# A change to a kernel

A Trainium2 kernel in raw Bass. Each change is traced through the code before it is run; then its result is given, and at the end why.

## The inputs

From the reference program:

~~~python
kernel_name = 'mk_xattn_ffn_d2_seqx_r4_5add20'
~~~

The reference program's inputs, by name, type and shape:

~~~text
x: float32 [4, 512, 256]
ctx_1024: float32 [4, 512, 256]
L0_xattn_W_diff: float32 [256, 256]
L0_xattn_b_diff: float32 [256]
L0_xattn_ln_g: float32 [256]
L0_xattn_ln_b: float32 [256]
L0_xattn_W1: float32 [1024, 256]
L0_xattn_b1: float32 [1024]
L0_xattn_W2: float32 [256, 1024]
L0_xattn_b2: float32 [256]
L0_ffn_W_in: float32 [256, 256]
L0_ffn_b_in: float32 [256]
L0_ffn_W_gate: float32 [256, 8]
L0_ffn_b_gate: float32 [8]
L0_ffn_W1: float32 [8, 256, 1024]
L0_ffn_b1: float32 [8, 1024]
L0_ffn_W2: float32 [8, 1024, 256]
L0_ffn_b2: float32 [8, 256]
L0_ffn_W_out: float32 [256, 256]
L0_ffn_b_out: float32 [256]
L1_xattn_Wq: float32 [256, 256]
L1_xattn_bq: float32 [256]
L1_xattn_Wk: float32 [256, 256]
L1_xattn_bk: float32 [256]
L1_xattn_Wv: float32 [256, 256]
L1_xattn_bv: float32 [256]
L1_xattn_Wo: float32 [256, 256]
L1_xattn_bo: float32 [256]
L1_ffn_w_red: float32 [256, 16]
L1_ffn_wg: float32 [8, 16]
L1_ffn_W1: float32 [8, 256, 512]
L1_ffn_b1: float32 [8, 512]
L1_ffn_W2: float32 [8, 512, 256]
L1_ffn_b2: float32 [8, 256]
~~~

## The kernel

This version passes the check below. Parts that the changes do not touch are left out, as marked.

~~~python
import numpy as np
import concourse.bass as bass
from concourse import mybir
from contextlib import ExitStack
from itertools import islice
F32 = mybir.dt.float32
F32R = mybir.dt.float32r
F16 = mybir.dt.float16
I32 = mybir.dt.int32
U32 = mybir.dt.uint32
ALU = mybir.AluOpType
ACT = mybir.ActivationFunctionType
AX = mybir.AxisListType
NB, TB, P, D = 4, 4, 128, 256
NT = NB * TB
S = 512
# ... lines 17 to 22 left out
NH, HD = 16, 16
WS = 64.0
# ... lines 25 to 31 stand in the diff
    def wait_ge(self, sem, value):
        if value > self.seen.get(sem.name, 0):
            self.eng.wait_ge(sem, value)
            self.seen[sem.name] = value
class Steps:
    def __init__(self, sem):
        self.sem, self.n, self.last = sem, {}, None
# ... lines 39 to 44 left out
        self.ap, self.full, self.out = ap, full, out
        self.mm, self.ev, self.before = (full, use), (out, use), (out, use - 1)
class Ring:
# ... lines 48 to 50 left out
    def take(self):
        n, i = divmod(self.at, len(self.banks))
        self.at += 1
        return Bank(*self.banks[i], self.base[i] + n + 1)
    def skip(self, n):
        self.at += n
    def rest(self, w):
        assert self.at == self.total, (self.at, self.total)
        for i, (_, _, out) in enumerate(self.banks):
            w.wait_ge(out, self.base[i] + (self.at + len(self.banks) - 1 - i) // len(self.banks))
def weave(*gens):
    gens = [g for g in gens if g is not None]
    while gens:
        for g in list(gens):
            if next(g, gens) is gens:
                gens.remove(g)
def beside(main, *sides, drain=True):
    due = [0.0] * len(sides)
    for _ in main:
        for i, (side, rate) in enumerate(sides):
            due[i] += rate
            while due[i] >= 1:
                due[i] -= 1
                next(side, None)
    for side, _ in sides:
        weave(side if drain else None)
def pause(n):
    for _ in range(n):
        yield
# ... lines 80 to 82 left out
def nothing():
    return iter(())
# ... lines 85 to 95 left out
def build(nc, a, out):
    ctx = ExitStack()
    with ctx:
        sems = {}
        def sem(name):
            if name not in sems:
                sems[name] = ctx.enter_context(nc.semaphore("s_" + name))
            return sems[name]
        b0 = nc.sbuf_base + (-nc.sbuf_base) % 64
        PZ = Zone(nc, b0, 40 * K)
# ... lines 106 to 109 left out
        X = PZ("X", 128, NT, D)
# ... lines 111 to 121 left out
        Wqkv = PZ("Wqkv", 128, 4, 2, D)
        wred, wg8 = PZ("wred", 128, 2, 16), PZ("wg8", 8, 16)
        pp, b1m = PZ("pp", 128, 16), PZ("b1m", 128, 64)
# ... lines 125 to 161 left out
        XN = FZ("XN", 128, 4, D)
# ... lines 163 to 212 left out
        AT = Zone(nc, MZ.start, 128 * K)
        QS = [AT(f"QS{i}", 128, 8, S, dt=F32R) for i in range(3)]
        KS = [AT(f"KS{i}", 128, 8, S, dt=F32R) for i in range(2)]
        VA = [AT(f"VA{i}", 128, 4, NH, 32) for i in range(2)]
        EZ = Split2(Zone(nc, WA.start, 18 * K), Zone(nc, SZ.start, 16 * K))
        EX = [EZ(f"EX{i}", 128, 2, S) for i in range(8)]
# ... lines 219 to 222 left out
        QHL = [AT("QHL0", 128, 2, S, dt=F32R)]
        CX = AT("CX", 128, 4, D)
        QHL.append(nc.alloc_sbuf_tensor_at("QHL1", [128, 2, S], F32R, offset=AT.at))
        XQ = AT("XQ", 128, 4, D)
        XTR = AT("XTR", 128, 2, S)
        last_zone = AT.at
        MTR = nc.alloc_sbuf_tensor_at("MTR", [128, S], F32R, offset=MT_off)
        AZ = Zone(nc, SZ.start + 16 * K, 3 * K)
        MXB = [AZ(f"MX{i}", 128, 4, NH) for i in range(2)]
# ... lines 232 to 248 left out
        XT1 = nc.alloc_sbuf_tensor_at("XT1", [128, 2, S], F32, offset=QHL_off)
        XR1 = nc.alloc_sbuf_tensor_at("XR1", [16, S], F32, offset=MT_off)
        EZ1 = Split2(Zone(nc, WA.start, 18 * K), Zone(nc, SZ.start, 16 * K))
        b2m1 = EZ1("b2m1", 128, E * D)
        E1 = Experts(1, [MZ.start + 32 * K, MZ.start + 48 * K, MZ.start + 64 * K, last_zone], 4, N1, ACT.Gelu, b1m1, b2m1, tei1, EZ1)
# ... lines 254 to 260 stand in the diff
        ring_of, uses = {}, {}
# ... lines 262 to 269 stand in the diff
                uses[BANK[i]] = uses.get(BANK[i], 0) + (total + len(ids) - 1 - k) // len(ids)
        def ring(name):
            return Ring(bank_ap, sem, *ring_of[name])
# ... lines 273 to 292 left out
        def q_loaded(b):
# ... lines 294 to 300 stand in the diff
            yield from pause(1 + 2 * len(splits[tag][0]))
        def order(p):
# ... lines 303 to 312 left out
            beside(h0, (kvs, 1.0), drain=False)
# ... lines 314 to 322 left out
            beside(p["mlp"](NB - 1), (p["moe_pre"](NB - 2), 1.0), (sp1, 1.4), drain=False)
            p["mlp_done"]()
            beside(p["moe_pre"](NB - 1), (sp1, 1.4), drain=False)
# ... lines 326 to 336 left out
            weave(mix[0])
            p["norms"]([0])
# ... lines 339 to 346 stand in the diff
            tails = {}
            for b in range(NB):
# ... lines 349 to 351 left out
                if last:
# ... lines 353 to 359 stand in the diff
                        1.1 if b else 1.6))
# ... lines 361 to 367 left out
            weave(down)
            p["experts"](E1, True)
            p["finish"]()
# ... lines 371 to 377 stand in the diff
            def start():
                load("ident", ident[:, :], a["ident"])
                load("x0", X[:, 0:4, :], xv[0])
# ... lines 381 to 414 left out
            def split(tag):
                chunks, ring = splits[tag]
# ... lines 417 to 443 left out
            def experts(M, deep):
# ... lines 445 to 454 left out
                def store(j):
                    for s in range(SUB):
                        w.wait_ge(*eD.take().ev)
# ... lines 458 to 467 left out
                    store(M.n - 1)
# ... lines 469 to 481 stand in the diff
                                r0 = 64 * j + 16 * g
                                load(f"qs{b % 2}", QS[b % 3][r0:r0 + 16, 2 * i + c, :].bitcast(F32),
                                     QHL[c][64 * j + i:64 * j + 64:4, x, :].bitcast(F32))
                    yield from pause(GAP)
            def load_half(b, half):
                sl = slice(4 * half, 4 * half + 4)
# ... lines 488 to 494 stand in the diff
                    for g, x in enumerate((0, 1, 0)):
                        r0 = 64 * j + 16 * g
                        load(f"ks{b % 2}{half}", KS[b % 2][r0:r0 + 16, sl, :].bitcast(F32), sv[j, x][:, sl])
            def load_v(b):
                w.wait_ge(sem("d_vw"), 16 * (b + 1))
                if b >= 2:
                    w.wait_ge(bO.banks[0][2], bO.base[0] + 4 * (b - 1))
                load(f"va{b % 2}", VA[b % 2][:, :, :, :], vd[b])
                yield
            def clear(i):
# ... lines 505 to 510 left out
                weave(load_v(i))
            def maxima(b, ahead=None):
                for half in range(2):
# ... lines 514 to 526 stand in the diff
                load("we", wg8[:, :], a["L1_ffn_wg"])
# ... lines 528 to 550 stand in the diff
                load("b2", b2m1[:, :], a["L1_ffn_b2"].rearrange("e d -> (e d)").partition_broadcast(128))
            def finish():
                for t in range(3, NT, 4):
                    w.wait_ge(sem("x4"), t // 4 + 1)
                    load("out", ov[:, t - 3:t + 1, :], X[:, t - 3:t + 1, :])
                w.wait_ge(sem("d_out"), n["out"])
            order(dict(start=start, kv_load=kv_load, loads1=loads1, loads2=loads2, pre=pre, s_exp=lambda b: pause(4), rest=lambda b: pause(8),
# ... lines 558 to 569 stand in the diff
                w.wait_ge(*k.before)
                for i, t in enumerate(tiles):
                    ins = pe.transpose(k.ap[0:t.shape[1], i * 128:(i + 1) * 128], t, ident[:, :])
                ins.then_inc(k.full, 1)
                return k
# ... lines 575 to 595 left out
            def rest(b):
                w.wait_ge(*et[b].ev)
                w.wait_ge(sem("d_wa"), 16)
                w.wait_ge(sem("neg"), 2)
                us = []
                for t in range(4):
                    k = Y.take()
                    w.wait_ge(*k.before)
                    for mc in range(4):
                        ins = pe.matmul(k.ap[:, 0:D + 1], ET[b % 2][:, mc, t * 128:(t + 1) * 128], CT[b % 2][:, mc, :], start=mc == 0, stop=mc == 3)
                    ins.then_inc(k.full, 1)
                    us.append(k)
                    if t % 2 == 1:
                        yield
                        for tt in (t - 1, t):
                            kt = T.take()
                            w.wait_ge(*kt.before)
                            w.wait_ge(*us[tt].ev)
                            for c in range(2):
                                ins = pe.transpose(kt.ap[:, c * 128:(c + 1) * 128], UB[tt % 2][:, c * 128:(c + 1) * 128], ident[:, :])
                            ins.then_inc(kt.full, 1)
                            ky = Y.take()
                            w.wait_ge(*ky.before)
                            w.wait_ge(*kt.ev)
                            for c in range(2):
                                ins = pe.matmul(ky.ap[:, 0:D], UT[tt % 2][:, c, :], WdT[:, c, :], start=c == 0, stop=c == 1)
                            ins.then_inc(ky.full, 1)
                            yield
                yield
                w.wait_ge(sem("z"), b + 1)
                for c in range(2):
                    transpose4(T, [UZ[:, t, c * 128:(c + 1) * 128] for t in range(4)])
                yield
            def mlp(b):
# ... lines 630 to 632 left out
                for hc in range(8):
# ... lines 634 to 639 left out
                    ins.then_inc(k.full, 1)
                    yield
                w.wait_ge(*lo_token("a"))
                for t in range(4):
                    k = Y.take()
                    w.wait_ge(*k.before)
# ... lines 646 to 650 left out
                    ins.then_inc(k.full, 1)
                    yield
                yield
            def project(r, src, wi, c):
# ... lines 655 to 661 stand in the diff
                w.wait_ge(sem("d_wc"), 16)
# ... lines 663 to 665 left out
                for t in range(4):
                    k = Y.take()
                    w.wait_ge(*k.before)
                    for kk in range(2):
                        ins = pe.matmul(k.ap[:, 0:D], KVC[b % 2][:, kk, t * 128:(t + 1) * 128], Wqkv[:, 2, kk, :], start=kk == 0, stop=kk == 1)
                    ins.then_inc(k.full, 1)
                    yield
            def moe_pre(b):
# ... lines 674 to 676 left out
                for c in range(2):
                    kx = transpose4(T, [XN[:, t, c * 128:(c + 1) * 128] for t in range(4)])
# ... lines 679 to 681 left out
                for t in range(4):
# ... lines 683 to 686 left out
                    ins.then_inc(kh.full, 1)
                    if t % 2:
                        yield
                w.wait_ge(*kh.ev)
                for c in range(2):
                    kx = transpose4(T, [XN[:, t, c * 128:(c + 1) * 128] for t in range(4)])
                yield from pause(2)
                w.wait_ge(*kx.ev)
                k = Y.take()
                w.wait_ge(*k.before)
# ... lines 697 to 699 left out
                ins.then_inc(k.full, 1)
# ... lines 701 to 707 stand in the diff
                m2 = r.M[:, :, :].rearrange("p t e -> p (t e)")
                w.wait_ge(*k1.before)
                w.wait_ge(*k2.before)
                w.wait_ge(sem("ones"), 1)
                w.wait_ge(sem(f"onehot{r.L}"), 1)
                pe.matmul(k1.ap[:, 0:128], U[:, :], m2, start=True, stop=True).then_inc(k1.full, 1)
# ... lines 714 to 720 stand in the diff
                def load(j):
                    k = eX.take()
                    w.wait_ge(*k.before)
# ... lines 724 to 729 left out
                    ins.then_inc(k.full, 1)
# ... lines 731 to 778 left out
            def combine(b):
# ... lines 780 to 784 left out
                w.wait_ge(*k.ev)
                for t in range(4):
                    k = cY.take()
                    w.wait_ge(*k.before)
                    for c in range(2):
                        ins = pe.matmul(k.ap[:, 0:D], MT[b % 2][:, c, t * 128:(t + 1) * 128], Wout[:, c, :], start=c == 0, stop=c == 1)
                    ins.then_inc(k.full, 1)
                    if t % 2:
                        yield
            def qprep(b):
# ... lines 795 to 826 stand in the diff
                    g, kc = divmod(q, 4)
                    if kc == 0:
                        box["o"] = o.take()
# ... lines 830 to 837 stand in the diff
                    ins.then_inc(box["o"].full if kc == 3 else sem("av"), 1)
                    if kc == 3:
                        box[g] = box["o"]
                def norm(g, r):
                    w.wait_ge(*box[g].ev)
                    k = r.take()
                    w.wait_ge(*k.before)
                    for t in range(4):
                        ins = pe.transpose(k.ap[:, t * 128:(t + 1) * 128], OS[g % 2][:, t * 128:(t + 1) * 128], ident[:, :])
                    ins.then_inc(k.full, 1)
                    return k
                w.wait_ge(sem(f"d_one{b % 2}"), 32)
# ... lines 850 to 872 stand in the diff
                    k = norm(3, r)
                    yield from pause(GAP + 1)
                    w.wait_ge(*k.ev)
# ... lines 876 to 880 left out
                    for t in range(4):
                        k = r.take()
                        w.wait_ge(*k.before)
                        for c in range(2):
                            w.wait_ge(*ks[c].ev)
                            ins = pe.matmul(k.ap[:, 0:D], XTR[:, c, t * 128:(t + 1) * 128], Wqkv[:, 3, c, :], start=c == 0, stop=c == 1)
# ... lines 887 to 895 stand in the diff
            def gate(b):
# ... lines 897 to 914 stand in the diff
                ins.then_inc(k.full, 1)
                yield
                yield from pause(GAP)
# ... lines 918 to 930 stand in the diff
                act.activation(dst, view(k.ap), f, **kw).then_inc(k.out, 1)
            def pre(b):
# ... lines 933 to 945 left out
                for src, dst, o in ((TQ, LQ, 0), (TC, LC, 4)):
                    for t in range(4):
                        ins = act.activation(dst[:, t, :], src[:, t, :], ACT.Ln, scale=rr8[i][:, 8 + o + t:9 + o + t],
                                             bias=rr8[i][:, 16 + o + t:17 + o + t])
# ... lines 950 to 961 left out
            def rest(b):
                for t in range(4):
                    Y.take()
                    if t % 2 == 1:
                        yield
                        for tt in (t - 1, t):
                            read_out(T, UT[tt % 2][:, :, :], view=lambda x: x[:, 0:256].rearrange("p (c n) -> p c n", c=2))
                            Y.take()
                            yield
                yield
                T.skip(2)
                yield
# ... lines 974 to 1038 left out
            def experts(M, deep):
# ... lines 1040 to 1043 left out
                for j in range(M.n):
                    reg = act.value_load(M.te[1][0:1, j:j + 1].bitcast(I32), min_val=0, max_val=(E - 1) * hc_n)
                    for g in range(hc_n // 2):
# ... lines 1047 to 1050 left out
                        for h2 in range(2):
                            ins = act.activation(M.m32[x % 2][:, h2, :], k.ap[:, h2 * TOK:(h2 + 1) * TOK], M.func,
                                                 bias=M.b1[:, bass.ds(reg + 2 * g + h2, 1)], scale=1.0 / WS)
# ... lines 1054 to 1057 left out
            def combine(b):
                yield
                for t in range(4):
# ... lines 1061 to 1063 left out
                    act.activation(MO[b % 2][:, t, :], GB[tt][:, 0, :], ACT.Copy, scale=ww[:, 0, tt:tt + 1]).then_inc(sem("mo_a"), 1)
# ... lines 1065 to 1070 left out
            def qprep(b):
# ... lines 1072 to 1076 left out
                for t in range(4):
                    ins = act.activation(XQ[:, t, :], X[:, 4 * b + t, :], ACT.Identity, scale=nt[:, at + t:at + t + 1], bias=sh[:, at + t:at + t + 1])
# ... lines 1079 to 1116 stand in the diff
                    r.skip(1)
                    yield from pause(GAP + 1)
                    for c in range(2):
# ... lines 1120 to 1126 stand in the diff
                        yield from pause(2)
                tails[b] = tail()
            def gate(b):
                yield from pause(GAP)
# ... lines 1131 to 1156 stand in the diff
                v.tensor_single_scalar(i1.bitcast(I32), x.bitcast(I32), 1, ALU.logical_shift_right).then_inc(*c.up("v"))
                v.tensor_scalar(hv, x, -0.5, None, ALU.mult, ALU.bypass)
                w.wait_ge(*c.last)
                v.tensor_scalar(y.bitcast(I32), i1.bitcast(I32), -1.0, float(0x5f3759df), ALU.mult, ALU.add).then_inc(*c.up("v"))
                for _ in range(3):
                    w.wait_ge(*c.last)
                    v.tensor_tensor(t1, y, hv, ALU.mult).then_inc(*c.up("v"))
                    w.wait_ge(*c.last)
                    v.tensor_tensor(t1, t1, y, ALU.mult).then_inc(*c.up("v"))
                    w.wait_ge(*c.last)
                    v.scalar_tensor_tensor(out=y, in0=t1, scalar=1.5, in1=y, op0=ALU.add, op1=ALU.mult).then_inc(*c.up("v"))
# ... lines 1168 to 1228 left out
            def rest(b):
# ... lines 1230 to 1476 left out
            def combine(b):
# ... lines 1478 to 1487 left out
                for t in range(4):
                    k = cY.take()
                    w.wait_ge(*k.mm)
                    v.tensor_tensor(X[:, 4 * b + t, :], k.ap[:, 0:D], X[:, 4 * b + t, :], ALU.add).then_inc(k.out, 1)
# ... lines 1492 to 1495 left out
            def norms(bs):
# ... lines 1497 to 1499 left out
                for i, (m, r) in enumerate(sc):
                    ins = v.scalar_tensor_tensor(out=sh[:, i:i + 1], in0=m, scalar=-1.0, in1=r, op0=ALU.mult, op1=ALU.mult)
                ins.then_inc(*c.up("ln3"))
# ... lines 1503 to 1540 stand in the diff
                                    ALU.mult).then_inc(k.out, 1)
# ... lines 1542 to 1551 stand in the diff
                    yield from pause(GAP + 1)
                    for cc in range(2):
                        k = r.take()
                        if cc and b == NB - 1:
                            w.wait_ge(*k.mm)
                            v.tensor_copy(XTR[:, cc, :], k.ap).then_inc(k.out, 1)
                        yield from pause(GAP)
                    w.wait_ge(sem("xbo"), b + 1)
                    for t in range(4):
                        k = r.take()
                        w.wait_ge(*k.mm)
                        v.tensor_tensor(X[:, 4 * b + t, :], k.ap[:, 0:D], X[:, 4 * b + t, :], ALU.add).then_inc(k.out, 1)
# ... lines 1564 to 1566 left out
            def wg_norm():
                w.wait_ge(sem("d_we"), 3 * 16)
                v.tensor_tensor(wgt[:, 0:16], wg8[:, :], wg8[:, :], ALU.mult).then_inc(*c.up("v"))
                w.wait_ge(*c.last)
                v.tensor_reduce(wgt[:, 16:17], wgt[:, 0:16], AX.X, ALU.add).then_inc(*c.up("v"))
                rsqrt(wgt[:, 16:17], 1, wgt[:, 20:24], parts=E)
                w.wait_ge(*c.last)
                v.tensor_tensor(wgt[:, 17:18], wgt[:, 16:17], wgt[:, 20:21], ALU.mult).then_inc(*c.up("v"))
                w.wait_ge(*c.last)
                v.tensor_scalar(wgt[:, 17:18], wgt[:, 17:18], 1e-4, None, ALU.max, ALU.bypass).then_inc(*c.up("v"))
                w.wait_ge(*c.last)
# ... lines 1578 to 1584 stand in the diff
                sc = ln_stats([X[:, 4 * b + t, :] for t in range(4)], lng1[b % 2], [x3_done[4 * b + t] for t in range(4)])
                w.wait_ge(*q_loaded(NB - 1))
                w.wait_ge(sem("x_lo1"), b)
                for t in range(4):
                    ins = v.tensor_scalar(XQ[:, t, :], X[:, 4 * b + t, :], *sc[t], ALU.subtract, ALU.mult)
# ... lines 1590 to 1601 stand in the diff
                w.wait_ge(*k.ev)
# ... lines 1603 to 1615 left out
                        ins.then_inc(*c.up("x4"))
# ... lines 1617 to 1623 stand in the diff
            Sx, Y = ring("S"), ring("Y")
# ... lines 1625 to 1639 left out
            def rest(b):
                for _ in range(2):
                    Y.skip(2)
                    yield
                    for _ in range(2):
                        Y.skip(1)
                        yield
                q = Q[b % 3]
                w.wait_ge(sem("z"), b + 1)
                pool.tensor_tensor(q[:, :, :], q[:, :, :], b2a.unsqueeze(1).to_broadcast([128, 4, D]), ALU.add).then_inc(sem("fb"), 1)
                yield
                w.wait_ge(sem("h_hi"), b + 1)
                zc = UZ[:, :, :].rearrange("p t (c n) -> p c t n", c=2)
                hi, lo = (HT[b % 2][:, i, :, :].rearrange("p c (t n) -> p c t n", t=4) for i in range(2))
                for c in range(2):
                    ins = pool.tensor_tensor(lo[:, c], zc[:, c], hi[:, c], ALU.subtract)
                ins.then_inc(sem("h_lo"), 1)
                yield
# ... lines 1658 to 1715 left out
            def qprep(b):
# ... lines 1717 to 1722 left out
            def attend(b, tails):
                tails[b] = pause(24)
                yield from pause(64)
            def gate(b):
# ... lines 1727 to 1729 left out
                pool.tensor_tensor(hs[:, :, D:2 * D], XQ[:, :, :], hs[:, :, 0:D], ALU.subtract).then_inc(sem("x_lo1"), 1)
# ... lines 1731 to 1735 left out
                    gather(E1.obuf, pi1, 0, t, GB1[t][:, :])
# ... lines 1737 to 1743 stand in the diff
        block.gpsimd(pool_program)
# ... lines 1745 to 1747 left out
def layouts(v):
# ... lines 1749 to 1765 left out
    pp = np.zeros((128, 16), f)
# ... lines 1767 to 1799 left out
~~~

## The check

Each version is built for the chip and then run in the instruction-level simulator with its race detector on. The run must end, and the outputs must be finite and agree with the reference within bounds. A version can fail by a data race, a semaphore race, a deadlock, NaN or inf, wrong values, a read of memory that it has not written, or a refusal by the build. The simulator fills memory that was never written with NaN and refuses most reads of bytes that still belong to an earlier tile.

## Change 1, to the kernel above

~~~diff
--- before.py
+++ after.py
@@ -25,7 +25,7 @@
 K = 1024
 CH = 1024
 GAP, MP, QR = 3, 5, 3
-BANK = {i: i for i in range(8)} | {"p4": 4, "p6": 6}
+BANK = {i: i for i in range(8)} | {"p0": 0, "p2": 2}
 class Waits:
     def __init__(self, eng):
         self.eng, self.seen = eng, {}
@@ -254,7 +254,7 @@
         GB1 = [nc.alloc_sbuf_tensor_at(f"GB1_{i}", [128, D], F32, offset=MZ.start + i * K) for i in range(NT)]
         PB = [ctx.enter_context(nc.psum_tensor(f"pb{i}", [128, 1024], F32)) for i in range(4)]
         bank_ap = {i: PB[i // 2][:, i % 2 * 512:i % 2 * 512 + 512] for i in range(8)}
-        bank_ap |= {"p4": PB[2][:, :], "p6": PB[3][:, :]}
+        bank_ap |= {"p0": PB[0][:, :], "p2": PB[1][:, :]}
         xv = a["x"].rearrange("b (t p) d -> b p t d", p=128)
         cv = a["ctx_1024"].rearrange("b (t p) d -> b p t d", p=128)
         ov = out.rearrange("b (t p) d -> p (b t) d", p=128)
@@ -262,8 +262,7 @@
         for name, ids, total in (
                 ("T", [0, 1], 14 * NB), ("S", [2, 3, 4], 14 * NB), ("Y", [5, 6, 7], 21 * NB + 2),
                 ("eX0", [0, 1], N0), ("eU0", [2, 3, 4], 4 * N0), ("eD0", [5, 6, 7], SUB * N0), ("cT", [4, 5], 2 * NB), ("cY", [6, 7], 4 * NB),
-                ("X", [0], 6 * NB + 10 * (NB - 1) + 3), ("M1", [1, 2, 3], 32), ("M", [2, 3], 32 + 64 * (NB - 1) + 1 + 4 * NB),
-                ("S2", ["p4", "p6"], 32 * NB), ("o", [1], 4 * NB), ("R", [0, 4, 5, 6, 7], 7 + 2),
+                ("M", ["p0", "p2"], (32 + 2 + 4 + 3 + 4) * NB + 7 * (NB - 1) + 1), ("S2", [4, 5, 6], 64 * NB), ("o", [7], 4 * NB), ("R", [4, 5, 6, 7], 7 + 2),
                 ("eX1", [0, 1], N1), ("eU1", [2, 3, 4], 2 * N1), ("eD1", [5, 6, 7], SUB * N1)):
             ring_of[name] = ids, [uses.get(BANK[i], 0) for i in ids], total
             for k, i in enumerate(ids):
@@ -294,7 +293,7 @@
             return sem(f"d_qs{b % 2}"), 768 * (b // 2 + 1)
         def av_token(m):
             n = m // 2
-            return (sem("mm_1"), ring_of["o"][1][0] + n // 4 + 1) if n % 4 == 3 else (sem("av"), n // 4 * 3 + n % 4 + 1)
+            return (sem("mm_7"), ring_of["o"][1][0] + n // 4 + 1) if n % 4 == 3 else (sem("av"), n // 4 * 3 + n % 4 + 1)
         def nop(*_):
             return iter(())
         def skip_split(tag):
@@ -339,8 +338,8 @@
             beside(chain(*mix[1:]), (p["qprep"](0), QR))
             p["norms"]([1, 2, 3])
             m0 = p["maxima"](0)
-            weave(islice(m0, 33))
-            p["attend_begin"]()
+            beside(islice(m0, 40), (p["qprep"](1), 1.0))
+            p["attend_loads"]()
             def gates(bs):
                 for b in bs:
                     yield from p["gate"](b)
@@ -353,7 +352,6 @@
                     p["wg_norm"]()
                 beside(p["attend"](b, tails),
                        (chain(tails[b - 1] if b else nothing(), p["load_v"](b + 1) if 1 <= b < NB - 1 else nothing(),
-                              p["qprep"](1) if b == 0 else nothing(),
                               p["qprep"](b + 2) if b + 2 < NB else nothing(),
                               p["split"]("n") if last else nothing()), 1.0 if b else 1.3),
                        (gates(range(NB - 1)) if last else chain(nothing() if b else m0, p["maxima"](b + 1, b + 2 if b + 2 < NB else None)),
@@ -371,7 +369,7 @@
         def sync_program(sync):
             w = Waits(sync)
             n = {}
-            bO, X0, S2, s2 = ring("o"), ring("X"), ring("S2"), []
+            bO, M, S2, s2 = ring("o"), ring("M"), ring("S2"), []
             def load(name, o, i):
                 n[name] = n.get(name, 0) + 16
                 return sync.dma_start(o, i).then_inc(sem("d_" + name), 16)
@@ -469,13 +467,13 @@
             def qprep(b):
                 yield from pause(5)
                 for c in range(2):
-                    X0.take()
+                    M.take()
                     yield from pause(GAP)
                 for c in range(2):
-                    w.wait_ge(*X0.take().ev)
+                    w.wait_ge(*M.take().ev)
                     if b == 3:
-                        w.wait_ge(*s2[30].ev)
-                        w.wait_ge(*s2[31].ev)
+                        for k in s2[61:64]:
+                            w.wait_ge(*k.ev)
                     for j in range(2):
                         for g, x in enumerate((0, 0, 1)):
                             for i in range(4):
@@ -488,7 +486,7 @@
                 for c in range(2):
                     w.wait_ge(sem(f"d_kw{c}"), 16 * (b + 1))
                 if b >= 2:
-                    for k in s2[32 * (b - 2) + 16 * half + 14:32 * (b - 2) + 16 * half + 16]:
+                    for k in s2[64 * (b - 2) + 32 * half + 29:64 * (b - 2) + 32 * half + 32]:
                         w.wait_ge(*k.ev)
                 sv = kd[b].rearrange("q (j r b) c n -> j q r (b c) n", j=2, r=16)
                 for j in range(2):
@@ -514,13 +512,16 @@
                     for t in range(4):
                         if ahead is not None and (half, t) == (1, 3):
                             load_half(ahead, 0)
-                        yield from pause(8)
-                    w.wait_ge(*X0.take().ev)
+                        for _ in range(4):
+                            M.skip(1)
+                            yield
+                            yield
+                    w.wait_ge(*M.take().ev)
                     for h in range(8):
                         r0 = 64 * (h % 2) + 48
                         load("qm", QS[b % 3][r0:r0 + 1, 4 * half + h // 2, :].bitcast(F32), MTR[h:h + 1, :].bitcast(F32))
                     yield
-            def attend_begin():
+            def attend_loads():
                 w.wait_ge(sem("xo"), NB)
                 load("we", b1m1[:, :], a["b1m1"])
                 load("we", wred[:, :, :], a["wred"])
@@ -528,23 +529,28 @@
             def attend(b, tails):
                 def tail():
                     yield from pause(4)
-                    X0.skip(1)
+                    M.skip(1)
                     yield from pause(GAP + 1)
                     for c in range(2):
-                        X0.take()
+                        M.take()
                         yield from pause(GAP)
                     for t in range(4):
-                        X0.take()
+                        M.take()
                         yield from pause(2)
                 for n in range(32):
-                    s2.append(S2.take())
+                    s2.extend([S2.take(), S2.take()])
                     yield
                     if n in (12, 20, 28):
-                        X0.skip(1)
+                        M.skip(1)
                     yield
                 tails[b] = tail() if b < NB - 1 else pause(24)
             def gate(b):
-                yield from pause(3 * GAP + 1 + GAP + 1 + GAP)
+                yield from pause(GAP)
+                for n in (GAP, GAP, GAP + 1):
+                    M.skip(1)
+                    yield from pause(n)
+                M.skip(1)
+                yield from pause(GAP + 1)
             def attend_done():
                 w.wait_ge(*lo_token("n"))
                 w.wait_ge(bO.banks[0][2], bO.base[0] + 4 * NB)
@@ -558,12 +564,12 @@
                        mlp=lambda b: pause(13), kv=kv, split=split, moe_pre=lambda b: pause(12), kv_done=nop, zero_rows=zero_rows,
                        stage1_done=stage1_done, mlp_done=mlp_done, route=nop, route_done=nop, experts=experts, combine_begin=nop,
                        combine=lambda b: pause(6), clear=clear, norms=nop, qprep=qprep, load_half=load_half,
-                       load_v=load_v, maxima=maxima, attend_begin=attend_begin, attend=attend, wg_norm=nop, gate=gate,
+                       load_v=load_v, maxima=maxima, attend_loads=attend_loads, attend=attend, wg_norm=lambda: M.skip(1), gate=gate,
                        attend_done=attend_done, finish=finish))
         def tensor_program(pe):
             w = Waits(pe)
-            T, Sx, Y, X0, M1 = ring("T"), ring("S"), ring("Y"), ring("X"), ring("M1")
-            o, cT, cY, M2, S2, R = ring("o"), ring("cT"), ring("cY"), ring("M"), ring("S2"), ring("R")
+            T, Sx, Y, psum_m = ring("T"), ring("S"), ring("Y"), ring("M")
+            o, cT, cY, S2, R = ring("o"), ring("cT"), ring("cY"), ring("S2"), ring("R")
             et, lt = {}, {}
             def transpose4(r, tiles):
                 k = r.take()
@@ -655,7 +661,7 @@
                 k = r.take()
                 w.wait_ge(*k.before)
                 for kk in range(2):
-                    ins = pe.matmul(k.ap, Wqkv[:, wi, kk, c * 128:(c + 1) * 128], src[:, kk, :], start=kk == 0, stop=kk == 1)
+                    ins = pe.matmul(k.ap[:, 0:S], Wqkv[:, wi, kk, c * 128:(c + 1) * 128], src[:, kk, :], start=kk == 0, stop=kk == 1)
                 ins.then_inc(k.full, 1)
             def kv(b):
                 w.wait_ge(sem(f"d_ctt{b % 2}"), 16 * (b // 2 + 1))
@@ -701,7 +707,7 @@
                 yield
             def route(r):
                 if r is R1:
-                    for x in (S2, X0, o):
+                    for x in (S2, o):
                         x.rest(w)
                 y = Y if r is R0 else R
                 k1, k2 = y.take(), y.take()
@@ -714,7 +720,7 @@
                 pe.matmul(k2.ap[:, 0:128], ones[:, :], m2, start=True, stop=True).then_inc(k2.full, 1)
             def experts(M, deep):
                 L, hc_n = M.L, M.hc
-                for x in (T, Sx, Y) if L == 0 else (R, M2):
+                for x in (T, Sx, Y) if L == 0 else (R, psum_m):
                     x.rest(w)
                 eX, eU, eD = ring(f"eX{L}"), ring(f"eU{L}"), ring(f"eD{L}")
                 regs = {}
@@ -795,32 +801,30 @@
                 yield from pause(5)
                 w.wait_ge(sem("xq"), b + 1)
                 for c in range(2):
-                    k = transpose4(X0, [XQ[:, t, c * 128:(c + 1) * 128] for t in range(4)])
+                    k = transpose4(psum_m, [XQ[:, t, c * 128:(c + 1) * 128] for t in range(4)])
                     yield from pause(GAP)
                 w.wait_ge(sem("d_wd"), 16)
                 w.wait_ge(*k.ev)
                 for c in range(2):
-                    project(X0, XTR, 0, c)
+                    project(psum_m, XTR, 0, c)
                     yield from pause(GAP)
             def maxima(b, ahead=None):
                 for half in range(2):
                     w.wait_ge(*q_loaded(b))
                     w.wait_ge(sem(f"d_ks{b % 2}{half}"), 96 * (b // 2 + 1))
                     for t in range(4):
-                        for h in range(8 * half, 8 * half + 8):
-                            s, r0 = h // 2, h % 2 * 64
-                            k = max_ring[0].take()
+                        for s in range(4 * half, 4 * half + 4):
+                            k = psum_m.take()
                             w.wait_ge(*k.before)
-                            pe.matmul(k.ap, QS[b % 3][r0:r0 + 48, s, t * 128:(t + 1) * 128], KS[b % 2][r0:r0 + 48, s, :],
-                                      start=True, stop=True).then_inc(k.full, 1)
+                            for j in range(2):
+                                ins = pe.matmul(k.ap[:, j * S:(j + 1) * S], QS[b % 3][64 * j:64 * j + 48, s, t * 128:(t + 1) * 128],
+                                                KS[b % 2][64 * j:64 * j + 48, s, :], start=True, stop=True)
+                            ins.then_inc(k.full, 1)
+                            yield
                             yield
                     w.wait_ge(*k.ev)
-                    transpose4(X0, [MXB[b % 2][:, t, 8 * half:8 * half + 8] for t in range(4)])
-                    yield
-            max_ring = [M1]
-            def attend_begin():
-                M1.rest(w)
-                max_ring[0] = M2
+                    transpose4(psum_m, [MXB[b % 2][:, t, 8 * half:8 * half + 8] for t in range(4)])
+                    yield
             def attend(b, tails):
                 box = {}
                 def av(q):
@@ -830,8 +834,8 @@
                         w.wait_ge(*box["o"].before)
                         w.wait_ge(sem(f"d_va{b % 2}"), 16 * (b // 2 + 1))
                     m = 32 * b + 2 * q
-                    w.wait_ge(*exps[m].ev)
-                    w.wait_ge(*exps[m + 1].ev)
+                    for k in exps[2 * m:2 * m + 4]:
+                        w.wait_ge(*k.ev)
                     for i in range(4):
                         ins = pe.matmul(box["o"].ap[32 * i:32 * i + 32, :], VA[b % 2][:, kc, 4 * g + i, :], EX[(m + i // 2) % len(EX)][:, i % 2, :],
                                         start=kc == 0, stop=kc == 3)
@@ -850,23 +854,22 @@
                 for n in range(32):
                     g, kc, s = n // 8, n % 8 // 2, n // 8 * 2 + n % 2
                     w.wait_ge(sem("d_qm"), 128 * (2 * b + g // 2 + 1))
-                    k = exps[32 * b + n] = S2.take()
-                    w.wait_ge(*k.before)
                     for j in range(2):
-                        ins = pe.matmul(k.ap[:, j * S:(j + 1) * S], KS[b % 2][64 * j:64 * j + 49, s, kc * 128:(kc + 1) * 128],
-                                        QS[b % 3][64 * j:64 * j + 49, s, :], start=True, stop=True)
-                    ins.then_inc(k.full, 1)
+                        k = S2.take()
+                        w.wait_ge(*k.before)
+                        pe.matmul(k.ap, KS[b % 2][64 * j:64 * j + 49, s, kc * 128:(kc + 1) * 128], QS[b % 3][64 * j:64 * j + 49, s, :],
+                                  start=True, stop=True).then_inc(k.full, 1)
+                        exps.append(k)
                     yield
                     if n in (12, 20, 28):
-                        norm((n - 12) // 8, X0)
+                        norm((n - 12) // 8, psum_m)
                     if n % 2 and n >= 3:
                         av((n - 3) // 2)
                     yield
                 if b == NB - 1:
-                    X0.rest(w)
                     S2.rest(w)
                 def tail():
-                    r = R if b == NB - 1 else X0
+                    r = R if b == NB - 1 else psum_m
                     av(15)
                     yield
                     yield from pause(3)
@@ -887,9 +890,9 @@
                         ins.then_inc(k.full, 1)
                         yield from pause(2)
                 tails[b] = tail()
-            exps = {}
+            exps = []
             def wg_norm():
-                k = M2.take()
+                k = psum_m.take()
                 w.wait_ge(*k.before)
                 w.wait_ge(sem("wgn"), 1)
                 pe.transpose(k.ap[0:16, 0:E], wgt[:, 32:48], ident[0:E, 0:E]).then_inc(k.full, 1)
@@ -897,18 +900,18 @@
                 yield from pause(GAP)
                 w.wait_ge(sem("xg"), b + 1)
                 for c in range(2):
-                    kx = transpose4(M2, [XQ[:, t, c * 128:(c + 1) * 128] for t in range(4)])
+                    kx = transpose4(psum_m, [XQ[:, t, c * 128:(c + 1) * 128] for t in range(4)])
                     yield from pause(GAP)
                 w.wait_ge(*kx.ev)
-                k = M2.take()
+                k = psum_m.take()
                 w.wait_ge(*k.before)
                 for c in range(2):
-                    ins = pe.matmul(k.ap[0:16, :], wred[:, c, :], XT1[:, c, :], start=c == 0, stop=c == 1)
+                    ins = pe.matmul(k.ap[0:16, 0:S], wred[:, c, :], XT1[:, c, :], start=c == 0, stop=c == 1)
                 ins.then_inc(k.full, 1)
                 yield
                 yield from pause(GAP)
                 w.wait_ge(*k.ev)
-                k = M2.take()
+                k = psum_m.take()
                 w.wait_ge(*k.before)
                 for t in range(4):
                     ins = pe.matmul(k.ap[:, t * E:(t + 1) * E], XR1[:, t * 128:(t + 1) * 128], wgT[:, :], start=True, stop=True)
@@ -918,13 +921,14 @@
             order(dict(start=nop, kv_load=nop, loads1=nop, loads2=nop, pre=pre, s_exp=s_exp, rest=rest, mlp=mlp, kv=kv, split=skip_split,
                        moe_pre=moe_pre, kv_done=nop, zero_rows=nop, stage1_done=nop, mlp_done=nop, route=route, route_done=nop, experts=experts,
                        combine_begin=nop, combine=combine, clear=nop, norms=nop, qprep=qprep, load_half=nop,
-                       load_v=lambda b: pause(1), maxima=maxima, attend_begin=attend_begin, attend=attend, wg_norm=wg_norm, gate=gate,
+                       load_v=lambda b: pause(1), maxima=maxima, attend_loads=nop, attend=attend, wg_norm=wg_norm, gate=gate,
                        attend_done=nop, finish=nop))
         def scalar_program(act):
             w = Waits(act)
-            T, Sx, Y, X0, M2 = ring("T"), ring("S"), ring("Y"), ring("X"), ring("M")
+            T, Sx, Y, psum_m = ring("T"), ring("S"), ring("Y"), ring("M")
             o, cT, S2, R = ring("o"), ring("cT"), ring("S2"), ring("R")
-            in_attention = []
+            def bank(x):
+                return x[:, 0:S]
             def read_out(r, dst, f=ACT.Copy, view=lambda x: x, **kw):
                 k = r.take()
                 w.wait_ge(*k.mm)
@@ -1079,38 +1083,38 @@
                 ins.then_inc(sem("xq"), 1)
                 yield from pause(5)
                 for c in range(2):
-                    read_out(X0, XTR[:, c, :])
+                    read_out(psum_m, XTR[:, c, :], view=bank)
                     yield from pause(GAP)
                 for c in range(2):
-                    k = X0.take()
+                    k = psum_m.take()
                     w.wait_ge(*k.mm)
-                    act.activation(QHL[c][:, 0, :], k.ap, ACT.Identity, bias=pp[:, 12 + c:13 + c]).then_inc(sem("q_hi"), 1)
+                    act.activation(QHL[c][:, 0, :], k.ap[:, 0:S], ACT.Identity, bias=pp[:, 12 + c:13 + c]).then_inc(sem("q_hi"), 1)
                     yield from pause(GAP)
             def maxima(b, ahead=None):
                 for half in range(2):
-                    for _ in range(32):
-                        M2.skip(len(in_attention))
+                    for _ in range(16):
+                        psum_m.skip(1)
                         yield
-                    X0.take()
-                    yield
-            def attend_begin():
-                in_attention.append(1)
+                        yield
+                    psum_m.skip(1)
+                    yield
             def attend(b, tails):
                 for n in range(32):
                     m = 32 * b + n
-                    k = S2.take()
                     if m >= len(EX):
                         w.wait_ge(*av_token(m - len(EX)))
-                    w.wait_ge(*k.mm)
-                    act.activation(EX[m % len(EX)][:, :, :], k.ap.rearrange("p (i n) -> p i n", i=2), ACT.Exp, scale=0.25).then_inc(k.out, 1)
+                    for i in range(2):
+                        k = S2.take()
+                        w.wait_ge(*k.mm)
+                        act.activation(EX[m % len(EX)][:, i, :], k.ap, ACT.Exp, scale=0.25).then_inc(k.out, 1)
                     yield
                     if n in (10, 18, 26):
                         read_out(o, OS[(n - 10) // 8 % 2][:, :])
                     if n in (12, 20, 28):
-                        X0.skip(1)
+                        psum_m.skip(1)
                     yield
                 def tail():
-                    r = R if b == NB - 1 else X0
+                    r = R if b == NB - 1 else psum_m
                     yield
                     read_out(o, OS[1][:, :])
                     yield from pause(3)
@@ -1120,7 +1124,7 @@
                         if c and b == NB - 1:
                             r.skip(1)
                         else:
-                            read_out(r, XTR[:, c, :])
+                            read_out(r, XTR[:, c, :], view=bank)
                         yield from pause(GAP)
                     for t in range(4):
                         r.skip(1)
@@ -1131,26 +1135,25 @@
                 w.wait_ge(*q_loaded(NB - 1))
                 w.wait_ge(sem("d_qm"), 128 * 2 * NB)
                 for c in range(2):
-                    read_out(M2, XT1[:, c, :])
+                    read_out(psum_m, XT1[:, c, :], view=bank)
                     yield from pause(GAP)
                 w.wait_ge(sem("xg"), b + 1)
                 act.activation(HL1[:, 4 * b:4 * b + 4, 0:D], XQ[:, :, :], ACT.Copy).then_inc(sem("x_hi1"), 1)
                 yield
-                read_out(M2, XR1[:, :], view=lambda x: x[0:16, :])
+                read_out(psum_m, XR1[:, :], view=lambda x: x[0:16, 0:S])
                 yield from pause(GAP)
-                M2.skip(1)
+                psum_m.skip(1)
                 yield
                 yield from pause(GAP)
             order(dict(start=nop, kv_load=nop, loads1=nop, loads2=nop, pre=pre, s_exp=s_exp, rest=rest, mlp=mlp, kv=kv, split=split,
                        moe_pre=moe_pre, kv_done=nop, zero_rows=nop, stage1_done=nop, mlp_done=nop, route=route, route_done=nop, experts=experts,
                        combine_begin=nop, combine=combine, clear=nop, norms=nop, qprep=qprep, load_half=nop,
-                       load_v=lambda b: pause(1), maxima=maxima, attend_begin=attend_begin, attend=attend, wg_norm=lambda: M2.skip(1), gate=gate,
+                       load_v=lambda b: pause(1), maxima=maxima, attend_loads=nop, attend=attend, wg_norm=lambda: psum_m.skip(1), gate=gate,
                        attend_done=nop, finish=nop))
         def vector_program(v):
             w, c = Waits(v), Steps(sem)
-            T, Sx, Y, X0, M1 = ring("T"), ring("S"), ring("Y"), ring("X"), ring("M1")
-            cY, M2, R = ring("cY"), ring("M"), ring("R")
-            max_ring = [M1]
+            T, Sx, Y, psum_m = ring("T"), ring("S"), ring("Y"), ring("M")
+            cY, R = ring("cY"), ring("R")
             def rsqrt(x, n, tmp, parts=128):
                 y, i1, t1, hv = (tmp[0:parts, k * n:(k + 1) * n] for k in range(4))
                 w.wait_ge(*c.last)
@@ -1503,38 +1506,37 @@
             def qprep(b):
                 yield from pause(5)
                 for cc in range(2):
-                    X0.take()
+                    psum_m.take()
                     yield from pause(GAP)
                 for cc in range(2):
-                    k = X0.take()
+                    k = psum_m.take()
                     w.wait_ge(sem("q_hi"), 2 * b + cc + 1)
                     if b:
                         w.wait_ge(*q_loaded(b - 1))
-                    v.scalar_tensor_tensor(out=QHL[cc][:, 1, :], in0=k.ap, scalar=pp[:, 12 + cc:13 + cc], in1=QHL[cc][:, 0, :].bitcast(F32),
+                    v.scalar_tensor_tensor(out=QHL[cc][:, 1, :], in0=k.ap[:, 0:S], scalar=pp[:, 12 + cc:13 + cc], in1=QHL[cc][:, 0, :].bitcast(F32),
                                            op0=ALU.add, op1=ALU.subtract).then_inc(k.out, 1)
                     yield from pause(GAP)
             def maxima(b, ahead=None):
                 mx = MXB[b % 2]
                 for half in range(2):
                     for t in range(4):
-                        for h in range(8 * half, 8 * half + 8):
-                            k = max_ring[0].take()
+                        for s in range(4 * half, 4 * half + 4):
+                            k = psum_m.take()
                             w.wait_ge(*k.mm)
-                            v.tensor_reduce(mx[:, t, h:h + 1], k.ap, AX.X, ALU.max).then_inc(k.out, 1)
+                            v.tensor_reduce(mx[:, t, 2 * s:2 * s + 2], k.ap.rearrange("p (j n) -> p j n", j=2), AX.X, ALU.max).then_inc(k.out, 1)
                             yield
-                    k = X0.take()
+                            yield
+                    k = psum_m.take()
                     w.wait_ge(*k.mm)
                     w.wait_ge(sem("d_qm"), 128 * (2 * b + half))
-                    v.tensor_scalar(MTR[0:8, :], k.ap[0:8, :], -1.0, None, ALU.mult, ALU.bypass).then_inc(k.out, 1)
-                    yield
-            def attend_begin():
-                max_ring[0] = M2
+                    v.tensor_scalar(MTR[0:8, :], k.ap[0:8, 0:S], -1.0, None, ALU.mult, ALU.bypass).then_inc(k.out, 1)
+                    yield
             def attend(b, tails):
                 cxv = CX[:, :, :].rearrange("p a n -> p (a n)").rearrange("p (t h d) -> p t h d", t=4, h=NH)
                 def norm(g, r):
                     k, rc = r.take(), RC[g % 2]
                     w.wait_ge(*k.mm)
-                    kv_ = k.ap.rearrange("p (t j x) -> p t j x", t=4, j=4)
+                    kv_ = k.ap[:, 0:S].rearrange("p (t j x) -> p t j x", t=4, j=4)
                     v.reciprocal(rc[:, :, :, 0], kv_[:, :, :, 16]).then_inc(*c.up("v"))
                     w.wait_ge(*c.last)
                     v.tensor_tensor(cxv[:, :, 4 * g:4 * g + 4, :], kv_[:, :, :, 0:16], rc[:, :, :, :].to_broadcast([128, 4, 4, 16]),
@@ -1542,10 +1544,10 @@
                 for n in range(32):
                     yield
                     if n in (12, 20, 28):
-                        norm((n - 12) // 8, X0)
+                        norm((n - 12) // 8, psum_m)
                     yield
                 def tail():
-                    r = R if b == NB - 1 else X0
+                    r = R if b == NB - 1 else psum_m
                     yield
                     yield from pause(3)
                     norm(3, r)
@@ -1578,7 +1580,7 @@
                 v.reciprocal(wgt[:, 18:19], wgt[:, 17:18]).then_inc(*c.up("v"))
                 w.wait_ge(*c.last)
                 v.tensor_scalar(wgt[:, 32:48], wg8[:, :], wgt[:, 18:19], None, ALU.mult, ALU.bypass).then_inc(*c.up("wgn"))
-                k = M2.take()
+                k = psum_m.take()
                 w.wait_ge(*k.mm)
                 v.tensor_copy(wgT[:, :], k.ap[0:16, 0:E]).then_inc(k.out, 1)
             def gate(b):
@@ -1590,12 +1592,12 @@
                 ins.then_inc(*c.up("xg"))
                 yield from pause(GAP)
                 for cc in range(2):
-                    M2.take()
+                    psum_m.take()
                     yield from pause(GAP)
-                M2.take()
+                psum_m.take()
                 yield
                 yield from pause(GAP)
-                k = M2.take()
+                k = psum_m.take()
                 yield
                 w.wait_ge(*k.mm)
                 v.tensor_copy(lgz1[:, 4 * b:4 * b + 4, :], k.ap[:, 0:4 * E].rearrange("p (t e) -> p t e", e=E)).then_inc(k.out, 1)
@@ -1617,7 +1619,7 @@
             order(dict(start=start, kv_load=nop, loads1=nop, loads2=nop, pre=pre, s_exp=s_exp, rest=rest, mlp=mlp, kv=kv, split=split,
                        moe_pre=moe_pre, kv_done=nop, zero_rows=zero_rows, stage1_done=nop, mlp_done=nop, route=route, route_done=nop, experts=experts,
                        combine_begin=combine_begin, combine=combine, clear=nop, norms=norms, qprep=qprep, load_half=nop,
-                       load_v=lambda b: pause(1), maxima=maxima, attend_begin=attend_begin, attend=attend, wg_norm=wg_norm, gate=gate,
+                       load_v=lambda b: pause(1), maxima=maxima, attend_loads=nop, attend=attend, wg_norm=wg_norm, gate=gate,
                        attend_done=nop, finish=finish))
         def pool_program(pool):
             w = Waits(pool)
@@ -1737,7 +1739,7 @@
             order(dict(start=nop, kv_load=nop, loads1=nop, loads2=nop, pre=pre, s_exp=s_exp, rest=rest, mlp=mlp, kv=kv, split=skip_split,
                        moe_pre=moe_pre, kv_done=nop, zero_rows=nop, stage1_done=nop, mlp_done=nop, route=route, route_done=nop, experts=lambda *_: None,
                        combine_begin=nop, combine=combine, clear=nop, norms=nop, qprep=qprep, load_half=nop,
-                       load_v=lambda b: pause(1), maxima=lambda b, ahead=None: pause(66), attend_begin=nop, attend=attend, wg_norm=nop, gate=gate,
+                       load_v=lambda b: pause(1), maxima=lambda b, ahead=None: pause(66), attend_loads=nop, attend=attend, wg_norm=nop, gate=gate,
                        attend_done=nop, finish=finish))
         block = ctx.enter_context(nc.Block())
         block.sync(sync_program)
~~~

### Trace

1. The hunks in order.
 - BANK and bank_ap: the pair views move from banks 4-5 and 6-7 to p0 (banks 0,1) and p2 (banks 2,3).
 - Ring table: X, M1 and the old M become one ring M on [p0, p2]. S2 becomes single banks 4,5,6 with 64*NB uses. o moves to bank 7, and R to 4..7.
 - av_token: mm_1 becomes mm_7.
 - order(): m0 runs 40 steps beside qprep(1), attend_begin becomes attend_loads, and qprep(1) leaves attend(0).
 - sync: X0 becomes M, s2 ranges go from two entries to three, and maxima and gate now skip M.
 - tensor: maxima writes two heads per pair slot, S2 is taken per head, exps is a list, and norm, tail, gate and wg_norm use psum_m.
 - scalar: two exps per n, `bank` views, psum_m throughout.
 - vector: one tensor_reduce over [128,2,512], psum_m throughout.
 - pool: key rename only.

2. Total of M. Per block: maxima 32 + 2, qprep 4, norms at n = 12, 20, 28 give 3, gate 4. Tails add 1+2+4 = 7 for three blocks, and wg_norm adds 1. This equals `(32 + 2 + 4 + 3 + 4) * NB + 7 * (NB - 1) + 1`. The `rest` assertion holds.

3. S2 and o. Each n takes two, so 64 per block. av(q) uses m = 32b+2q and `exps[2 * m:2 * m + 4]`: for q=0 entries 0..3, for q=15 of block 0 entries 60..63, all appended by n=31. The EX halves are i = 0,1, matching `EX[(m + i // 2) % len(EX)][:, i % 2, :]`. The token for o follows bank 7 through `ring_of["o"][1][0]`. R takes 4,5,6,7,4,5,6 in the tail, then 7 and 4 in route, total 9. Bank 7 is guarded by R's base, which counts o.

4. Do pair slots cover their second bank? p0 counts only on bank 0's semaphores, while bank 1 was last used by eX0, and p2 covers bank 3 from eU0. PE must have consumed the copies of eX and eU data to issue the eD matmuls, and qprep(0) waits `xq`, which depends on the finished stage 1. Later, `for x in (T, Sx, Y) if L == 0 else (R, psum_m)` drains M before eX1. No conflict appears here.

5. Operand checks. Each matmul of a pair stays inside one bank, 512 fp32 columns, both with start=True. The reduction reads two PSUM banks in one VectorE instruction; the Trainium skill's advanced details state that trn2 allows reading multiple PSUM banks in one instruction. The q AP slices `[:, 0:S]` are all in place for 512-wide readers.

6. One ring now serves streams that are woven together, so every engine must take M in the same order. Maxima: tensor, vector, scalar and sync each take one and yield twice, 16 per half, then take one and yield. That is 66 steps everywhere, equal to pool's pause(66). `islice(m0, 40)` therefore cuts all at the same point.

7. Attend: the norm take lies between the first and second yield of n = 12, 20, 28 on all four engines. Counting `next` calls of the main generator, n's second half is call 2n+2, so the norms are in calls 26, 42 and 58. Tail: takes at calls 5, 9, 12, 15, 17, 19, 21 on sync, and the printed scalar and vector yields agree.

8. Gate, calls counted from 1. Tensor: pause(3), take at 4, pause(3), take at 7, pause(3), third take at 10, then yield and pause(3), fourth take at 14, and 17 yields in all. Sync with `for n in (GAP, GAP, GAP + 1)` gives 4, 7, 10, 14. Vector gives 4, 7, 10, 14. Scalar: takes at 4 and 7, pause(3), then the HL1 activation, `yield`, and only after it `read_out(psum_m, XR1[:, :], ...)`. Its third take is in call 11. Then pause(3) and skip at 14. Does another M take ever fall between calls 10 and 11 of a gate?

9. In the last block `gates(range(NB - 1))` runs at rate 1.1 beside attend(3). After main tick i, floor(1.1 i) gate calls are done: tick 9 gives 9, tick 10 gives 11, tick 24 gives 26, tick 25 gives 27, tick 26 gives 28. Gate 0's calls 10 and 11 both fall in tick 10, with nothing between them. Gate 1 starts at call 18, so its third take is call 27 on tensor, sync and vector, and call 28 on scalar. Call 27 is in tick 25 and call 28 in tick 26. `beside` advances main first, and main call 26 is exactly n=12's `norm` / `psum_m.skip(1)`. The tail of block 2 has no take left at that tick (its last is call 21).

10. Numbering this place N: tensor, vector and sync have gate 1's wred product at N (slot A) and the norm transposes at N+1 (slot B). Scalar skips N as the norm and takes N+1 for XR1. It waits for B's full count, copies rows 0..15 of the normalisation transposes into XR1, and increments B's out semaphore. Vector's norm increments the same out semaphore for the same use. Nobody increments A's out for use N.

11. What waits on A? Tensor gate: after the third take and `pause(GAP)` comes `w.wait_ge(*k.ev)`, with k = N, at gate call 31 in tick 29. It needs A's out at use N. The only reader meant to supply it has been counted on B, and the next use of A, N+2, is taken by PE after this wait. The PE queue stops there. Scalar then starves on S2 scores, vector on the fourth gate result, sync on later tokens.

12. Did the earlier kernel separate these? There gate used M2 and norm used X0, so the one-call slip could not exchange entries. The merge exposes it.

13. Side effects: ACT and DVE both read slot B after the same full count, unordered, which is a possible same-bank overlap. Two engines also raise B's out, though PE stops before taking B again. Whether the two reads overlap depends on timing, since ACT first has n=12's exps to finish.

14. Weighing: the missing increment of slot A is certain on every schedule, as the order of takes is fixed when the program is generated. The bank overlap and the double increment are possible earlier reports and rank lower. The forecast is a hang, with PE waiting for gate 1's third M entry during the last attention block.

Verdict before the run: it deadlocks (chance of passing: 4 in 100).

### Result

The version failed with a data race.

~~~text
PsumBankConflict: PSUM bank conflict (core 0): Activation READ(pb0) and the earlier DVE READ(pb0) both use PSUM bank 0, partitions 0-31, and nothing orders them: the earlier instruction is DVE instruction #1360 and engine Activation is only synchronized with DVE instructions through #1358.
Prior Instruction I-7708 : DVE Reciprocal wait:S[s_mm_0]>=136 out=[dt.float32@RC0_264_set:[[16, 128], [1, 16]]] in=[dt.float32@pb0_set+16:[[1024, 128], [32, 16]]]  update:S[s_v]++1
Current Instruction I-4172 : ACT Activation wait:S[s_mm_0]>=136 out=[dt.float32@XR1_307_set:[[512, 16], [1, 512]]] in=[dt.float32@pb0_set:[[1024, 16], [1, 512]], 0, 1, 0] func=ActivationFunctionType.Copy  update:S[s_ev_0]++1
~~~

## Trying a fix

Steps 8 to 10 found it, and step 13 named this report. The `RC0` reciprocal (DVE #1360) is norm 0, and the Activation is gate 1's `XR1` copy; both wait for `s_mm_0` >= 136. Scalar must take its third `M` entry in gate call 10.

~~~diff
--- before.py
+++ after.py
@@ -1140,6 +1140,6 @@
                 w.wait_ge(sem("xg"), b + 1)
                 act.activation(HL1[:, 4 * b:4 * b + 4, 0:D], XQ[:, :, :], ACT.Copy).then_inc(sem("x_hi1"), 1)
-                yield
                 read_out(psum_m, XR1[:, :], view=lambda x: x[0:16, 0:S])
+                yield
                 yield from pause(GAP)
                 psum_m.skip(1)
~~~

Scalar now takes entries at calls 4, 7, 10 and 14, like the other engines, and still yields 17 times, so the totals hold. `XR1` is read from pair p2 before the norm's p0 is skipped. ScalarE waits for the product slightly earlier, but the product needs only the `XT1` copies already issued, so no cycle arises. The remaining risk is a later fault in the last gate or in the left-out lines. Chance of passing: 85 in 100.

The patched version passed the check.

The run confirms that moving the third take cures the fault with rings still merged; the patched version was not run on a chip. Two words fail. "must take": tensor, vector and sync could instead take at call 11. "needs only the `XT1` copies": PE's queue and `w.wait_ge(*k.before)` also count.

## Why change 1 failed

The deciding rule is the message's: two engines that use one bank and quadrant must be ordered, reads included. Before the change the two streams lay in separate rings on separate banks, so ACT's later take could not meet the norm's entry. A chip would be harmed: `XR1` gets the wrong data and PE waits for an increment that never comes (not run). The Trainium skill's PSUM page makes overlapping reads an error too.

The trace in hindsight. The cause was found in steps 8 to 10; the ranking in step 14 was wrong. It set "the missing increment of slot A is certain on every schedule" above a bank overlap called "possible". Step 13 had assumed that the overlap needs the two reads to meet in time, because "ACT first has n=12's exps to finish". The check looks for an ordering, not for a meeting in time.

The printed code gave the order. PE issues the norm transposes in tick 26, before the gate wait that stops it in tick 29 by step 11's own count. Both readers then wait on the same full count, and no line makes ACT wait for DVE's reciprocal. The unordered pair is thus as certain as the hang and is reached before it.

ACT's half of the double increment of step 13 shows as `S[s_ev_0]++1`; DVE's half is in the code, as the `then_inc(k.out, 1)` of its norm, and not in the message. The patched version has neither it nor the hang's cause.

To carry over. When separate rings are merged into one that woven streams share, compare on every engine the order in which the streams take its entries, not only the number of takes. A difference in the call is harmless where no other stream's take falls between, as at gate 0. When one misplaced take gives both an unordered pair of PSUM accesses and a later stuck wait, rank them by which the instruction streams reach first.
